# A change to a kernel

A Trainium2 kernel in Tile for eight cores. Each change is traced through the code before it is run; then its result is given, and at the end why.

## The inputs

From the reference program:

~~~python
kernel_name = 'mk_sandwich_d2_jaxref_r8_ad774d'
~~~

The reference program's inputs, by name, type and shape, before any split over the cores:

~~~text
L0_attn_hidden_states: bfloat16 [8, 256, 256]
L0_attn_w_qkv: bfloat16 [256, 768]
L0_attn_b_qkv: bfloat16 [768]
L0_attn_w_proj: bfloat16 [256, 256]
L0_attn_b_proj: bfloat16 [256]
L0_ffn_router_w: bfloat16 [256, 64]
L0_ffn_router_bias: bfloat16 [64]
L0_ffn_wg: bfloat16 [64, 256, 64]
L0_ffn_wu: bfloat16 [64, 256, 64]
L0_ffn_wd: bfloat16 [64, 64, 256]
L0_ffn_swg: bfloat16 [2, 256, 256]
L0_ffn_swu: bfloat16 [2, 256, 256]
L0_ffn_swd: bfloat16 [2, 256, 256]
L1_attn_W_in: bfloat16 [9248, 256]
L1_attn_conv_w: bfloat16 [512, 1, 4]
L1_attn_conv_b: bfloat16 [512]
L1_attn_A_log: bfloat16 [32]
L1_attn_D_param: bfloat16 [512]
L1_attn_dt_bias: bfloat16 [32]
L1_attn_W_out: bfloat16 [256, 512]
L1_ffn_W0: bfloat16 [1024, 256]
L1_ffn_bias0: bfloat16 [1024]
L1_ffn_W1: bfloat16 [256, 1024]
L1_ffn_bias1: bfloat16 [256]
~~~

## The kernel

This version passes the check below.

~~~python
import math
import numpy as np
import ml_dtypes
from concourse import mybir
import concourse.bass as bass
BF = mybir.dt.bfloat16
F32 = mybir.dt.float32
ACTF = mybir.ActivationFunctionType
ALU = mybir.AluOpType
AX = mybir.AxisListType
def input_shard_spec():
    return {"L0_attn_hidden_states": (("core_a", "core_b", "hbm"), None, None)}
def _consts():
    bf = ml_dtypes.bfloat16
    ident = np.eye(128, dtype=np.float32)
    q = np.arange(128)
    mask = np.where(q[None, :] <= q[:, None], 0.0, -1.0e30).astype(np.float32)
    rows = np.zeros((2, 1280), np.float32)
    rows[0, 0:256] = 1.0
    rows[1, 0:256] = np.arange(256)
    slopes = np.float32([2.0 ** (-0.5 * (i + 1)) for i in range(16)])
    for h in range(16):
        r = slopes[h]
        for s in range(3):
            v = np.float32(np.asarray(r, bf))
            rows[0, 256 + 32 * h + 17 + s] = v
            r = np.float32(r - v)
            rows[1, 768 + 32 * h + 17 + s] = 1.0
        rows[0, 768 + 32 * h + 16] = 1.0
    eh = np.zeros((128, 32), np.float32)
    for s in range(3):
        for h in range(32):
            eh[32 * s + h, h] = 1.0
    big = np.concatenate([ident, mask, eh], axis=1).astype(bf)
    rows = rows.astype(bf)
    tri = (q[:, None] <= q[None, :]).astype(np.float32)
    tri2 = (q[:, None] > q[None, :]).astype(np.float32)
    return big, rows, np.concatenate([tri, tri2], axis=1).astype(np.float32)
def kernel(tc, ins, outs):
    nc = tc.nc
    out = outs[0]
    PE, V, A, G = nc.tensor, nc.vector, nc.scalar, nc.gpsimd
    cb_np, row_np, tri_np = _consts()
    row_d = nc.inline_tensor(row_np, name="kconst_row")
    cb_d = nc.inline_tensor(cb_np, name="kconst_bf")
    tri_d = nc.inline_tensor(tri_np, name="kconst_f32")
    def bcast(ap1d, n):
        return bass.AP(tensor=ap1d.tensor, offset=ap1d.offset, ap=[[0, 128], [1, n]])
    from contextlib import ExitStack
    with ExitStack() as es:
        wp = es.enter_context(tc.tile_pool(name="wp", bufs=1))
        sp = es.enter_context(tc.tile_pool(name="sp", bufs=2))
        sm = es.enter_context(tc.tile_pool(name="sm", bufs=2))
        rot = es.enter_context(tc.tile_pool(name="rot", bufs=4))
        pw = es.enter_context(tc.tile_pool(name="pw", bufs=4, space=bass.MemoryType.PSUM))
        pp = es.enter_context(tc.tile_pool(name="pp", bufs=1, space=bass.MemoryType.PSUM))
        pa = es.enter_context(tc.tile_pool(name="pa", bufs=2, space=bass.MemoryType.PSUM))
        def wk(dt=F32):
            return pw.tile([128, 512 if dt == F32 else 1024], dt, name="wk", tag="wk")
        def pk(t, dt=F32):
            return pp.tile([128, 512 if dt == F32 else 1024], dt, name=f"pk{t}", tag=f"pk{t}")
        def acc():
            return pa.tile([128, 512], F32, name="acc", tag="acc")
        x_in = ins["L0_attn_hidden_states"]
        cst = wp.tile([128, 288], BF, name="cst")
        rowc = wp.tile([128, 1280], BF, name="rowc")
        bA = wp.tile([128, 1024], BF, name="bA")
        wqkv = wp.tile([128, 2, 768], BF, name="wqkv")
        va = wp.tile([128, 2, 16, 17], BF, name="va")
        mhalf = wp.tile([128, 1], F32, name="mhalf")
        bB = wp.tile([128, 1824], BF, name="bB")
        zer = wp.tile([128, 272], BF, name="zer")
        wqp = wp.tile([128, 2, 16, 32], BF, name="wqp", tag="at_wqp")
        wkp = wp.tile([128, 2, 16, 32], BF, name="wkp", tag="at_wkp")
        npads = [wp.tile([128, 512], BF, name=f"npad{t}") for t in range(2)]
        xball = wp.tile([128, 2, 256], BF, name="xball")
        xb = [xball[:, t, :] for t in range(2)]
        nc.sync.dma_start(out=xball[:], in_=x_in[0].rearrange("(t p) n -> p t n", t=2))
        nc.sync.dma_start(out=wqkv[:], in_=ins["L0_attn_w_qkv"].rearrange("(k p) n -> p k n", k=2))
        G.memset(mhalf[:], -0.5)
        G.memset(rowc[:], 0.0)
        V.memset(wkp[:], 0.0)
        V.memset(bA[:], 0.0)
        V.memset(wqp[:], 0.0)
        A.dma_start(out=cst[:], in_=cb_d[:, :])
        nc.sync.dma_start(out=rowc[0:2, :], in_=row_d[:, :])
        nc.sync.dma_start(out=bA[0:1, 0:768], in_=ins["L0_attn_b_qkv"].rearrange("(o n) -> o n", o=1))
        nc.sync.dma_start(out=bA[0:1, 768:1024], in_=ins["L0_attn_b_proj"].rearrange("(o n) -> o n", o=1))
        A.preload_act_table_set("natural_log_exp_and_others")
        V.memset(zer[:], 0.0)
        G.memset(bB[:], 0.0)
        ident, mask, eh = cst[:, 0:128], cst[:, 128:256], cst[:, 256:288]
        posrow, browq, browk = rowc[:, 0:256], rowc[:, 256:768], rowc[:, 768:1280]
        onesrow = rowc[:, 0:128]
        wproj = wp.tile([128, 2, 256], BF, name="wproj")
        nc.sync.dma_start(out=wproj[:], in_=ins["L0_attn_w_proj"].rearrange("(k p) n -> p k n", k=2))
        rw = wp.tile([128, 2, 64], BF, name="rw")
        nc.sync.dma_start(out=rw[:], in_=ins["L0_ffn_router_w"].rearrange("(p k) n -> p k n", k=2))
        rbias = wp.tile([128, 64], BF, name="rbias")
        nc.sync.dma_start(out=rbias[:], in_=bcast(ins["L0_ffn_router_bias"][:], 64))
        alog = wp.tile([128, 32], BF, name="alog")
        nc.sync.dma_start(out=alog[:], in_=bcast(ins["L1_attn_A_log"][:], 32))
        swg = wp.tile([128, 2, 2, 256], BF, name="swg")
        nc.sync.dma_start(out=swg[:], in_=ins["L0_ffn_swg"].rearrange("s (p k) f -> p s k f", k=2))
        swu = wp.tile([128, 2, 2, 256], BF, name="swu")
        nc.sync.dma_start(out=swu[:], in_=ins["L0_ffn_swu"].rearrange("s (p k) f -> p s k f", k=2))
        swd = wp.tile([128, 4, 256], BF, name="swd")
        nc.sync.dma_start(out=swd[:], in_=ins["L0_ffn_swd"].rearrange("s (m p) d -> p (s m) d", p=128))
        NCH = 8
        wg, wu, wd = [], [], []
        for c in range(NCH):
            a = wp.tile([128, 8, 2, 64], BF, name=f"wg{c}")
            nc.sync.dma_start(out=a[:], in_=ins["L0_ffn_wg"][8 * c:8 * c + 8].rearrange("e (p k) f -> p e k f", k=2))
            b = wp.tile([128, 8, 2, 64], BF, name=f"wu{c}")
            nc.sync.dma_start(out=b[:], in_=ins["L0_ffn_wu"][8 * c:8 * c + 8].rearrange("e (p k) f -> p e k f", k=2))
            d = wp.tile([128, 4, 256], BF, name=f"wd{c}")
            nc.sync.dma_start(out=d[:], in_=ins["L0_ffn_wd"][8 * c:8 * c + 8].rearrange("(m e) f d -> (e f) m d", e=2))
            wg.append(a)
            wu.append(b)
            wd.append(d)
        tri = wp.tile([128, 256], F32, name="tri")
        nc.sync.dma_start(out=tri[:], in_=tri_d[:, :])
        cw = wp.tile([128, 512, 4], BF, name="cw")
        nc.sync.dma_start(out=cw[:].rearrange("p a b -> p (a b)"), in_=bcast(ins["L1_attn_conv_w"][:, :, :].flatten(), 2048))
        Dbc = wp.tile([128, 512], BF, name="Dbc")
        nc.sync.dma_start(out=Dbc[:], in_=bcast(ins["L1_attn_D_param"][:], 512))
        for nm, o, n in (("L1_attn_conv_b", 0, 512), ("L1_attn_dt_bias", 512, 32), ("L1_ffn_bias0", 544, 1024), ("L1_ffn_bias1", 1568, 256)):
            nc.sync.dma_start(out=bB[0:1, o:o + n], in_=ins[nm].rearrange("(o n) -> o n", o=1))
        Win = ins["L1_attn_W_in"]
        wvT = wp.tile([128, 2, 512], BF, name="wvT")
        nc.sync.dma_start_transpose(out=wvT[:], in_=Win[0:512, :])
        wgtT = wp.tile([128, 2, 512], BF, name="wgtT")
        nc.sync.dma_start_transpose(out=wgtT[:], in_=Win[512:1024, :])
        wdtT = wp.tile([128, 2, 32], BF, name="wdtT")
        nc.sync.dma_start_transpose(out=wdtT[:], in_=Win[9216:9248, :])
        wBT, wCT = [], []
        for c in range(4):
            a = wp.tile([128, 2, 1024], BF, name=f"wBT{c}", tag=f"wBTt{c}")
            nc.sync.dma_start_transpose(out=a[:], in_=Win[1024 + 1024 * c:2048 + 1024 * c, :])
            b = wp.tile([128, 2, 1024], BF, name=f"wCT{c}")
            nc.sync.dma_start_transpose(out=b[:], in_=Win[5120 + 1024 * c:6144 + 1024 * c, :])
            wBT.append(a)
            wCT.append(b)
        woT = wp.tile([128, 4, 256], BF, name="woT")
        nc.sync.dma_start_transpose(out=woT[:], in_=ins["L1_attn_W_out"][:, :])
        w0T = []
        w1T = []
        for k in range(2):
            a = wp.tile([128, 1, 1024], BF, name=f"w0T{k}")
            nc.sync.dma_start_transpose(out=a[:], in_=ins["L1_ffn_W0"][:, 128 * k:128 * k + 128])
            w0T.append(a[:, 0, :])
            a = wp.tile([128, 4, 256], BF, name=f"w1T{k}")
            nc.sync.dma_start_transpose(out=a[:], in_=ins["L1_ffn_W1"][:, 512 * k:512 * k + 512])
            w1T.append(a)
        qT = wp.tile([128, 4, 256], BF, name="qT", tag="at_qT")
        kT = wp.tile([128, 4, 256], BF, name="kT", tag="at_kT")
        def rstd(mv):
            rs = sm.tile([128, 1], F32, name="rs", tag="rs", bufs=4)
            ve = sm.tile([128, 1], F32, name="ve", tag="ve", bufs=4)
            V.tensor_scalar(ve[:], mv[:, 1:2], 1e-5, None, op0=ALU.add)
            G.tensor_tensor(rs[:], ve[:], mhalf[:], op=ALU.pow)
            return rs
        def stats(src):
            st = sm.tile([128, 6], F32, name="st", tag="st", bufs=4)
            V.bn_stats(out=st[:], in_=src)
            mv = sm.tile([128, 2], F32, name="mv", tag="mv", bufs=4)
            V.bn_aggr(out=mv[:], in_=st[:])
            return mv, rstd(mv)
        def norm(src, dst):
            mv, rs = stats(src)
            V.tensor_scalar(dst, src, mv[:, 0:1], rs[:], op0=ALU.subtract, op1=ALU.mult)
        def post(y, xold, name):
            mv, rs = stats(y)
            tmp = sp.tile([128, 256], F32, name="lnt", tag="lnt")
            V.tensor_scalar(tmp[:], y, mv[:, 0:1], None, op0=ALU.subtract)
            xn = sp.tile([128, 256], F32, name=name, tag=name)
            V.scalar_tensor_tensor(xn[:], tmp[:], rs[:], xold, op0=ALU.mult, op1=ALU.add)
            return xn
        def transT(t, src_aps, dst, eng):
            ps = pk(t, BF)
            n = len(src_aps)
            for i, s in enumerate(src_aps):
                PE.transpose(ps[:, 128 * i:128 * i + 128], s, ident)
            o = ps[:, 0:128 * n].rearrange("p (k n) -> p k n", k=n)
            if eng is A:
                A.copy(dst, o)
            else:
                V.tensor_copy(dst, o)
        def v4(ps):
            return ps[:].rearrange("p (a b) -> p a b", a=4)
        wj = wp.tile([128, 4, 2, 512], BF, name="wj")
        aexp = wp.tile([128, 32], F32, name="aexp")
        def attn(t):
            T = slice(128 * t, 128 * t + 128)
            def banks(diag, lhs, rhs):
                bks = [wk() for _ in range(4)]
                if diag:
                    for i in range(4):
                        PE.matmul(v4(bks[i]), lhs, rhs.rearrange("p (o n) -> p o n", o=1).broadcast_to([128, 4, 128]), start=True, stop=True)
                return bks
            if t == 0:
                b1 = banks(True, ident, mask)
            xn = sp.tile([128, 256], BF, name="xn1", tag="xn", bufs=3)
            mv, rs = stats(xb[t])
            yield
            V.tensor_scalar(xn[:], xb[t], mv[:, 0:1], rs[:], op0=ALU.subtract, op1=ALU.mult)
            xT = sp.tile([128, 2, 128], BF, name="x1T", tag="xT", bufs=4)
            transT(t, [xn[:, 0:128], xn[:, 128:256]], xT[:], V)
            yield
            for (w, br, dst) in ((wkp, browk, kT), (wqp, browq, qT)):
                ps = pk(0 if w is wkp else 1)
                for m in range(4):
                    o = ps[:, 128 * m:128 * m + 128]
                    for k in range(2):
                        PE.matmul(o, w[:, k, 4 * m:4 * m + 4, :], xT[:, k, :], start=(k == 0), stop=False)
                    PE.matmul(o, br[:, 128 * m:128 * m + 128], posrow[:, T], start=False, stop=True)
                A.copy(dst[:, :, T], v4(ps))
                yield
            mx = []
            for kt in range(t + 1):
                K = slice(128 * kt, 128 * kt + 128)
                nm = sm.tile([128, 4, 4], F32, name="nm", tag="nm")
                bks = b1 if t == 0 else banks(kt == t, ident, mask)
                for i in range(4):
                    for m in range(4):
                        R = slice(32 * i, 32 * i + 32)
                        PE.matmul(bks[i][:, 128 * m:128 * m + 128], qT[R, m, T], kT[R, m, K], start=(kt != t), stop=True, skip_group_check=True)
                for i in range(4):
                    V.tensor_reduce(nm[:, :, i], v4(bks[i]), axis=AX.X, op=ALU.max, negate=True)
                mx.append(nm)
                yield
            ps = pk(t)
            for k in range(2):
                PE.matmul(ps[:, 0:256], xT[:, k, :], wqkv[:, k, 512:768], start=(k == 0), stop=False)
            PE.matmul(ps[:, 0:256], onesrow, bA[:, 512:768], start=False, stop=True)
            A.copy(va[:, t, :, 0:16], ps[:, 0:256].rearrange("p (h d) -> p h d", h=16))
            npad = npads[t]
            dst = npad[:].rearrange("p (a b) -> p a b", a=16)[:, :, 16]
            if t == 0:
                V.tensor_copy(dst, mx[0][:].rearrange("p a b -> p (a b)"))
            else:
                V.tensor_tensor(dst, mx[0][:].rearrange("p a b -> p (a b)"), mx[1][:].rearrange("p a b -> p (a b)"), op=ALU.min)
            ps = pk(t, BF)
            for m in range(4):
                PE.transpose(ps[:, 128 * m:128 * m + 128], npad[:, 128 * m:128 * m + 128], ident)
            q2 = sp.tile([128, 4, 128], BF, name="q2", tag="w1k", bufs=4)
            V.tensor_tensor(q2[:], qT[:, :, T], ps[:, 0:512].rearrange("p (a b) -> p a b", a=4), op=ALU.add)
            yield
            av = acc()
            PE.matmul(av[:, 0:272], ident, zer[:], start=True, stop=True, skip_group_check=True)
            for kt in range(t + 1):
                K = slice(128 * kt, 128 * kt + 128)
                bks = banks(kt == t, mask, ident)
                for i in range(4):
                    for m in range(4):
                        R = slice(32 * i, 32 * i + 32)
                        PE.matmul(bks[i][:, 128 * m:128 * m + 128], kT[R, m, K], q2[R, m, :], start=(kt != t), stop=True, skip_group_check=True)
                for i in range(4):
                    p = rot.tile([128, 4, 128], BF, name="P", tag="P", bufs=5)
                    A.activation(p[:], v4(bks[i]), ACTF.Exp)
                    for m in range(4):
                        h = 4 * m + i
                        PE.matmul(av[:, 17 * h:17 * h + 17], p[:, m, :], va[:, kt, h, :], start=False, stop=True, skip_group_check=True)
                yield
            av3 = av[:, 0:272].rearrange("p (h d) -> p h d", h=16)
            ri = sm.tile([128, 16], F32, name="ri", tag="ri")
            V.reciprocal(ri[:], av3[:, :, 16])
            at = sp.tile([128, 256], BF, name="at", tag="at")
            V.tensor_tensor(at[:].rearrange("p (h d) -> p h d", h=16), av3[:, :, 0:16], ri[:].rearrange("p (h o) -> p h o", o=1).broadcast_to([128, 16, 16]), op=ALU.mult)
            aT = sp.tile([128, 2, 128], BF, name="aT", tag="xT", bufs=4)
            transT(t, [at[:, 0:128], at[:, 128:256]], aT[:], V)
            yield
            y = pk(t)
            for k in range(2):
                PE.matmul(y[:, 0:256], aT[:, k, :], wproj[:, k, :], start=(k == 0), stop=False)
            PE.matmul(y[:, 0:256], onesrow, bA[:, 768:1024], start=False, stop=True)
            X1[t] = post(y[:, 0:256], xb[t], "x1")
            yield
        def moe(t):
            x1 = X1[t]
            xn = sp.tile([128, 256], BF, name="xn2", tag="xn", bufs=3)
            norm(x1[:], xn[:])
            xn_k = xn[:].rearrange("p (n k) -> p k n", k=2)
            xT = sp.tile([128, 2, 128], BF, name="x2T", tag="xT", bufs=4)
            transT(t, [xn_k[:, 0, :], xn_k[:, 1, :]], xT[:], V)
            yield
            lg = pk(t)
            for k in range(2):
                PE.matmul(lg[:, 0:64], xT[:, k, :], rw[:, k, :], start=(k == 0), stop=(k == 1))
            sel = sm.tile([128, 64], F32, name="sel", tag="sel")
            V.tensor_tensor(sel[:], lg[:, 0:64], rbias[:], op=ALU.add)
            m8 = sm.tile([128, 8], F32, name="m8", tag="m8")
            V.max(m8[:], sel[:])
            nmx = sm.tile([128, 1], F32, name="nmx", tag="nmx")
            V.tensor_reduce(nmx[:], lg[:, 0:64], axis=AX.X, op=ALU.max, negate=True)
            ee = sm.tile([128, 64], F32, name="ee", tag="ee")
            A.activation(ee[:], lg[:, 0:64], ACTF.Exp, bias=nmx[:])
            em = sm.tile([128, 64], F32, name="em", tag="em")
            ssum = sm.tile([128, 1], F32, name="ssum", tag="ssum")
            V.scalar_tensor_tensor(em[:], sel[:], m8[:, 3:4], ee[:], op0=ALU.is_ge, op1=ALU.mult, accum_out=ssum[:])
            rsum = sm.tile([128, 1], F32, name="rsum", tag="rsum")
            V.reciprocal(rsum[:], ssum[:])
            cmb = sm.tile([128, 64], F32, name="cmb", tag="cmb")
            V.tensor_scalar(cmb[:], em[:], rsum[:], None, op0=ALU.mult)
            yield
            y = acc()
            order = [NCH] + list(range(NCH))
            hs = {}
            for ci in range(NCH + 2):
                if ci <= NCH:
                    c = order[ci]
                    g, u = wk(), wk()
                    for (ps, w, sw) in ((g, wg, swg), (u, wu, swu)):
                        for k in range(2):
                            rhs = w[c][:, :, k, :] if c < NCH else sw[:, :, k, :]
                            PE.matmul(ps[:], xT[:, k, :], rhs, start=(k == 0), stop=(k == 1))
                    sg = rot.tile([128, 512], BF, name="sg", tag="ra0")
                    A.activation(sg[:], g[:], ACTF.Silu)
                    gu = rot.tile([128, 512], BF, name="gu", tag="rb")
                    V.tensor_tensor(gu[:], sg[:], u[:], op=ALU.mult)
                    if c < NCH:
                        h = rot.tile([128, 512], BF, name="h", tag="rc")
                        G.tensor_tensor(h[:].rearrange("p (e f) -> p e f", e=8), gu[:].rearrange("p (e f) -> p e f", e=8), cmb[:, 8 * c:8 * c + 8].rearrange("p (e o) -> p e o", o=1).broadcast_to([128, 8, 64]), op=ALU.mult)
                    else:
                        h = gu
                    hs[ci] = h
                if ci > 0:
                    c = order[ci - 1]
                    h = hs.pop(ci - 1)
                    hT = rot.tile([128, 4, 128], BF, name="hT", tag="P", bufs=5)
                    transT(t, [h[:, 128 * j:128 * j + 128] for j in range(4)], hT[:], A if ci % 2 else V)
                    for j in range(4):
                        rhs = wd[c][:, j, :] if c < NCH else swd[:, j, :]
                        PE.matmul(y[:, 0:256], hT[:, j, :], rhs, start=(ci == 1 and j == 0), stop=(ci == NCH + 1 and j == 3))
                if t == 0 and 2 <= ci:
                    j, k = (ci - 2) // 2, (ci - 2) % 2
                    G.tensor_tensor(wj[:, j, k, :], wvT[:, k, :], cw[:, :, j], op=ALU.mult)
                yield
            X2[t] = post(y[:, 0:256], x1[:], "x2")
            yield
        x3T = wp.tile([128, 2, 259], BF, name="x3T")
        BT0 = [wp.tile([128, 8, 128], BF, name=f"BT0_{i}", tag=f"at_{n}") for i, n in enumerate(("wqp", "wkp", "qT", "kT"))]
        mst = {}
        c3s = [wp.tile([128, 128], BF, name=f"c3_{t}") for t in range(2)]
        def mamba(t):
            x2 = X2[t]
            xn = sp.tile([128, 256], BF, name="xn3", tag="xn", bufs=3)
            norm(x2[:], xn[:])
            o0 = 3 + 128 * t
            transT(t, [xn[:, 0:128], xn[:, 128:256]], x3T[:, :, o0:o0 + 128], V)
            xt = [x3T[:, k, o0:o0 + 128] for k in range(2)]
            yield
            vps = wk()
            for j in range(4):
                for k in range(2):
                    PE.matmul(vps[:], x3T[:, k, 128 * t + j:128 * t + j + 128], wj[:, j, k, :], start=(j == 0 and k == 0), stop=False)
            PE.matmul(vps[:], onesrow, bB[:, 0:512], start=False, stop=True)
            val = sp.tile([128, 512], BF, name="val", tag="val")
            gps = wk()
            for k in range(2):
                PE.matmul(gps[:], xt[k], wgtT[:, k, :], start=(k == 0), stop=(k == 1))
            gate = sp.tile([128, 512], BF, name="gate", tag="gate")
            dps = pk(t)
            for k in range(2):
                PE.matmul(dps[:, 0:32], xt[k], wdtT[:, k, :], start=(k == 0), stop=False)
            PE.matmul(dps[:, 0:32], onesrow, bB[:, 512:544], start=False, stop=True)
            A.activation(val[:], vps[:], ACTF.Silu)
            A.activation(gate[:], gps[:], ACTF.Silu)
            ab = sm.tile([128, 32], F32, name="ab", tag="ab")
            A.activation(ab[:], dps[:, 0:32], ACTF.Abs)
            yield
            stt = {}
            def proj(g):
                c, o = g // 2, 512 * (g % 2)
                bp, cp = wk(), wk()
                for (ps, w) in ((bp, wBT), (cp, wCT)):
                    for j in range(4):
                        for k in range(2):
                            PE.matmul(ps[:, 128 * j:128 * j + 128], w[c][:, k, o + 128 * j:o + 128 * j + 128], xt[k], start=(k == 0), stop=(k == 1))
                if t == 0:
                    BT = BT0[g // 2][:, 4 * (g % 2):4 * (g % 2) + 4, :]
                else:
                    BT = rot.tile([128, 4, 128], BF, name="BT", tag="BT", bufs=3)[:]
                A.copy(BT, v4(bp))
                CT = rot.tile([128, 4, 128], BF, name="CT", tag=f"ra{t}", bufs=4 - t)
                A.copy(CT[:], v4(cp))
                stt[g] = (BT, CT)
            A.preload_act_table_set("natural_log_exp_and_others")
            e1 = sm.tile([128, 32], F32, name="e1", tag="e1")
            A.activation(e1[:], ab[:], ACTF.Exp, scale=-1.0)
            proj(0)
            l1 = sm.tile([128, 32], F32, name="l1", tag="l1")
            A.activation(l1[:], e1[:], ACTF.Ln, bias=1.0)
            dt = sm.tile([128, 32], F32, name="dt", tag="dt")
            V.scalar_tensor_tensor(dt[:], dps[:, 0:32], 0.0, l1[:], op0=ALU.max, op1=ALU.add)
            ld = sm.tile([128, 32], F32, name="ld", tag="ld")
            V.scalar_tensor_tensor(ld[:], dt[:], -1.0, aexp[:], op0=ALU.mult, op1=ALU.mult)
            yield
            cps = pk(t)
            PE.matmul(cps[:, 0:32], tri[:, 0:128], ld[:], start=True, stop=True)
            PE.matmul(cps[:, 32:64], tri[:, 128:256], ld[:], start=True, stop=True)
            cum = sm.tile([128, 64], F32, name="cum", tag="cum")
            V.tensor_copy(cum[:], cps[:, 0:64])
            c3 = c3s[t]
            V.tensor_copy(c3[:, 0:32], cum[:, 0:32])
            r1 = sm.tile([128, 32], F32, name="r1", tag="r1")
            V.tensor_tensor(r1[:], cum[:, 0:32], c3[:, 0:32], op=ALU.subtract)
            V.tensor_copy(c3[:, 32:64], r1[:])
            V.tensor_tensor(c3[:, 64:96], r1[:], c3[:, 32:64], op=ALU.subtract)
            cT = sp.tile([128, 1, 128], BF, name="cumT", tag="cumT")
            transT(t, [c3[:]], cT[:], V)
            cms = {}
            def cmask(g):
                cm = rot.tile([128, 4, 128], F32, name="cm", tag="cm", bufs=2)
                G.affine_select(cm[:], cum[:, 4 * g:4 * g + 4].rearrange("p (h o) -> p h o", o=1).broadcast_to([128, 4, 128]), [[0, 4], [1, 128]], ALU.is_ge, 1.0e30, base=0, channel_multiplier=-1)
                cms[g] = cm
            if t == 0:
                cmask(0)
            proj(1)
            dv = sp.tile([128, 512], BF, name="dv", tag="w1k", bufs=4)
            G.tensor_tensor(dv[:], val[:], Dbc[:], op=ALU.mult)
            if t == 0:
                cmask(1)
                es0 = sm.tile([128, 32], F32, name="es0", tag="es0")
                A.activation(es0[:], cum[:, 32:64], ACTF.Exp)
                vs = wp.tile([128, 512], BF, name="vs")
                V.tensor_tensor(vs[:].rearrange("p (h d) -> p h d", h=32), val[:].rearrange("p (h d) -> p h d", h=32), es0[:].rearrange("p (h o) -> p h o", o=1).broadcast_to([128, 32, 16]), op=ALU.mult)
                mst["vs"] = vs
            else:
                ec = sm.tile([128, 32], F32, name="ec", tag="ec")
                A.activation(ec[:], cum[:, 0:32], ACTF.Exp)
            yield
            if t == 1:
                cmask(0)
                cmask(1)
            Y = acc()
            PE.matmul(Y[:], ident, dv[:], start=True, stop=True, skip_group_check=True)
            if t == 1:
                Yo = acc()
                PE.matmul(Yo[:], ident, zer[:, 0:1].broadcast_to([128, 512]), start=True, stop=True, skip_group_check=True)
            Ls = {}
            yTs = []
            def half(q):
                C = slice(256 * q, 256 * q + 256)
                yg = sp.tile([128, 256], BF, name="yg", tag="yg")
                if t == 0:
                    V.tensor_tensor(yg[:], Y[:, C], gate[:, C], op=ALU.mult)
                else:
                    y1 = sp.tile([128, 256], F32, name="y1", tag="y1", bufs=1)
                    V.tensor_tensor(y1[:].rearrange("p (h d) -> p h d", h=16), Yo[:, C].rearrange("p (h d) -> p h d", h=16), ec[:, 16 * q:16 * q + 16].rearrange("p (h o) -> p h o", o=1).broadcast_to([128, 16, 16]), op=ALU.mult)
                    y2 = sp.tile([128, 256], F32, name="y2", tag="y2", bufs=1)
                    V.tensor_tensor(y2[:], Y[:, C], y1[:], op=ALU.add)
                    V.tensor_tensor(yg[:], y2[:], gate[:, C], op=ALU.mult)
                yT = sp.tile([128, 2, 128], BF, name="yT", tag="yT", bufs=4)
                transT(t, [yg[:, 0:128], yg[:, 128:256]], yT[:], V)
                yTs.append(yT)
            for gi in range(9):
                if gi < 8:
                    g = gi
                    db = pk(t)
                    for j in range(4):
                        h = 4 * g + j
                        PE.matmul(db[:, 128 * j:128 * j + 128], eh[:, h:h + 1].broadcast_to([128, 128]), cT[:, 0, :], start=True, stop=True)
                    df = rot.tile([128, 4, 128], F32, name="df", tag="df", bufs=2)
                    V.tensor_tensor(df[:], v4(db), cms.pop(g)[:], op=ALU.subtract)
                    if g + 2 < 8:
                        cmask(g + 2)
                    L = rot.tile([128, 4, 128], BF, name="L", tag="rb")
                    A.activation(L[:], df[:], ACTF.Exp)
                    Ls[g] = L
                if gi > 0:
                    g = gi - 1
                    BT, CT = stt.pop(g)
                    L = Ls.pop(g)
                    cbp = wk()
                    for j in range(4):
                        PE.matmul(cbp[:, 128 * j:128 * j + 128], BT[:, j, :], CT[:, j, :], start=True, stop=True)
                    M = rot.tile([128, 4, 128], BF, name="M", tag="P", bufs=5)
                    V.tensor_tensor(M[:], v4(cbp), L[:], op=ALU.mult)
                    if t == 1:
                        cop = wk()
                        for j in range(4):
                            PE.matmul(cop[:, 128 * j:128 * j + 128], BT0[g // 2][:, 4 * (g % 2) + j, :], CT[:, j, :], start=True, stop=True)
                        Mo = rot.tile([128, 4, 128], BF, name="Mo", tag="rc")
                        if g % 4 == 3:
                            A.copy(Mo[:], v4(cop))
                        else:
                            V.tensor_copy(Mo[:], v4(cop))
                    for j in range(4):
                        h = 4 * g + j
                        PE.matmul(Y[:, 16 * h:16 * h + 16], M[:, j, :], val[:, 16 * h:16 * h + 16], start=False, stop=True, skip_group_check=True)
                    if t == 1:
                        for j in range(4):
                            h = 4 * g + j
                            PE.matmul(Yo[:, 16 * h:16 * h + 16], Mo[:, j, :], mst["vs"][:, 16 * h:16 * h + 16], start=False, stop=True, skip_group_check=True)
                if gi + 2 < 8:
                    proj(gi + 2)
                if gi in (4, 8):
                    half(gi // 4 - 1)
                yield
            yo = pk(t)
            for i in range(4):
                PE.matmul(yo[:, 0:256], yTs[i // 2][:, i % 2, :], woT[:, i, :], start=(i == 0), stop=(i == 3))
            X3[t] = post(yo[:, 0:256], x2[:], "x3")
            yield
        every = [wp.tile([128, 8, 256], BF, name=f"every{t}", tag=f"wBTt{t}") for t in range(2)]
        mine = wp.tile([128, 2, 256], BF, name="mine")
        def ffn(t):
            x3 = X3[t]
            xn = sp.tile([128, 256], BF, name="xn4", tag="xn", bufs=3)
            norm(x3[:], xn[:])
            xT = sp.tile([128, 2, 128], BF, name="x4T", tag="xT", bufs=4)
            transT(t, [xn[:, 0:128], xn[:, 128:256]], xT[:], V)
            hT = []
            for g in range(2):
                yield
                ps = pk(t)
                for j in range(4):
                    n = 4 * g + j
                    o = ps[:, 128 * j:128 * j + 128]
                    for k in range(2):
                        PE.matmul(o, w0T[k][:, 128 * n:128 * n + 128], xT[:, k, :], start=(k == 0), stop=False)
                    PE.matmul(o, bB[:, 544 + 128 * n:544 + 128 * n + 128], onesrow, start=False, stop=True)
                hh = rot.tile([128, 4, 128], BF, name="hT", tag="P", bufs=5)
                A.activation(hh[:], v4(ps), ACTF.Gelu)
                hT.append(hh)
            yield
            y = pk(t)
            for n in range(8):
                PE.matmul(y[:, 0:256], hT[n // 4][:, n % 4, :], w1T[n // 4][:, n % 4, :], start=(n == 0), stop=False)
            PE.matmul(y[:, 0:256], onesrow, bB[:, 1568:1824], start=False, stop=True)
            mv, rs = stats(y[:, 0:256])
            tmp = sp.tile([128, 256], F32, name="lnt", tag="lnt")
            V.tensor_scalar(tmp[:], y[:, 0:256], mv[:, 0:1], None, op0=ALU.subtract)
            V.scalar_tensor_tensor(mine[:, t, :], tmp[:], rs[:], x3[:], op0=ALU.mult, op1=ALU.add)
            yield
        X1, X2, X3 = {}, {}, {}
        def run(g, n=1000):
            for _ in range(n):
                if next(g, "end") == "end":
                    return
        gens = {"a": [attn(0), attn(1)], "m": [moe(0), moe(1)], "s": [mamba(0), mamba(1)], "f": [ffn(0), ffn(1)]}
        def go(spec):
            for w in spec.split():
                run(gens[w[0]]["AB".index(w[1])], int(w[2:] or 1))
        ET = mybir.EngineType
        with tc.manual_schedule(engines={ET.Activation, ET.Pool, ET.DVE}):
            go("aA1 aB1 aA1")
            for k in range(2):
                V.tensor_copy(wkp[:, k, :, 0:16], wqkv[:, k, 256:512].rearrange("p (h d) -> p h d", h=16))
                A.mul(wqp[:, k, :, 0:16], wqkv[:, k, 0:256].rearrange("p (h d) -> p h d", h=16), 1.0 / 16.0)
            V.tensor_copy(browk[0:1].rearrange("p (h c) -> p h c", h=16)[:, :, 0:16], bA[0:1, 256:512].rearrange("p (h d) -> p h d", h=16))
            A.mul(browq[0:1].rearrange("p (h c) -> p h c", h=16)[:, :, 0:16], bA[0:1, 0:256].rearrange("p (h d) -> p h d", h=16), 1.0 / 16.0)
            G.memset(va[:], 1.0)
            for t in range(2):
                G.memset(npads[t][:], 0.0)
            G.memset(x3T[:, :, 0:3], 0.0)
            for t in range(2):
                G.memset(c3s[t][:, 96:128], 0.0)
            A.activation(aexp[:], alog[:], ACTF.Exp)
            go("aB1 aA2 aB1")
        with tc.manual_schedule(engines={ET.Activation, ET.Pool}):
            go("aA1 aB1 aA2 aB1 aA1 aB1 aA1 mA1 aB1 mA1 aB1 mA1 aB1 mA1 aB1 mA1 aB1 mB1 mA1 mB1")
            go("mA1 mB1 mA1 mB1 mA1 mB1 mA1 mB1 mA1 mB1 mA1 mB1 mA9 mB1 sA1 mB1 mB1 sA1 mB1 mB9")
            go("sA1 sB1 sA2 sB1 sA2 sB1 sA1 sB1 sA9")
            go("sB7 fA1 sB1 fA1 sB9 fA9 fB9")
        with tc.collective(replica_groups=[list(range(8))], shared_outs=[every[0][:], every[1][:]], sems=2) as cc:
            s0, s1 = cc.sems
            for t, s in ((0, s0), (1, s1)):
                cc.remote_dma_broadcast_einops(every[t][:], mine[:, t], remote_sem=s, repeat="R p f -> S p R f")
            for t, s in ((0, s0), (1, s1)):
                cc.wait_inc(s, 16, acquire=[every[t][:]])
        for t in range(2):
            nc.sync.dma_start(out=out[:, 128 * t:128 * t + 128, :].rearrange("r p f -> p r f"), in_=every[t][:])
~~~

## The check

Each version is built for the chip and then run in the instruction-level simulator with its race detector on. The run must end, and the outputs must be finite and agree with the reference within bounds. A version can fail by a data race, a semaphore race, a deadlock, NaN or inf, wrong values, a read of memory that it has not written, or a refusal by the build. The simulator fills memory that was never written with NaN and refuses most reads of bytes that still belong to an earlier tile. Tile gives a tile its slot at its first write; tiles of one tag take their slots in the order in which the code first writes them, while other ready work may be reordered; a deadlock over slots is found when the kernel is built.

## Change 1, to the kernel above

~~~diff
--- before.py
+++ after.py
@@ -30,7 +30,7 @@
     eh = np.zeros((128, 32), np.float32)
     for s in range(3):
         for h in range(32):
-            eh[32 * s + h, h] = 1.0
+            eh[(0, 64, 96)[s] + h, h] = 1.0
     big = np.concatenate([ident, mask, eh], axis=1).astype(bf)
     rows = rows.astype(bf)
     tri = (q[:, None] <= q[None, :]).astype(np.float32)
@@ -86,7 +86,7 @@
         nc.sync.dma_start(out=rowc[0:2, :], in_=row_d[:, :])
         nc.sync.dma_start(out=bA[0:1, 0:768], in_=ins["L0_attn_b_qkv"].rearrange("(o n) -> o n", o=1))
         nc.sync.dma_start(out=bA[0:1, 768:1024], in_=ins["L0_attn_b_proj"].rearrange("(o n) -> o n", o=1))
-        A.preload_act_table_set("natural_log_exp_and_others")
+        A.preload_act_table_set("exp_and_others")
         V.memset(zer[:], 0.0)
         G.memset(bB[:], 0.0)
         ident, mask, eh = cst[:, 0:128], cst[:, 128:256], cst[:, 256:288]
@@ -107,6 +107,7 @@
         swd = wp.tile([128, 4, 256], BF, name="swd")
         nc.sync.dma_start(out=swd[:], in_=ins["L0_ffn_swd"].rearrange("s (m p) d -> p (s m) d", p=128))
         NCH = 8
+        NTANH = 5
         wg, wu, wd = [], [], []
         for c in range(NCH):
             a = wp.tile([128, 8, 2, 64], BF, name=f"wg{c}")
@@ -315,9 +316,15 @@
                             rhs = w[c][:, :, k, :] if c < NCH else sw[:, :, k, :]
                             PE.matmul(ps[:], xT[:, k, :], rhs, start=(k == 0), stop=(k == 1))
                     sg = rot.tile([128, 512], BF, name="sg", tag="ra0")
-                    A.activation(sg[:], g[:], ACTF.Silu)
                     gu = rot.tile([128, 512], BF, name="gu", tag="rb")
-                    V.tensor_tensor(gu[:], sg[:], u[:], op=ALU.mult)
+                    if t == 0 and ci < NTANH:
+                        th = rot.tile([128, 512], F32, name="th", tag="df", bufs=2)
+                        A.activation(th[:], g[:], ACTF.Tanh, scale=0.5)
+                        V.scalar_tensor_tensor(sg[:], th[:], 1.0, g[:], op0=ALU.add, op1=ALU.mult)
+                        V.scalar_tensor_tensor(gu[:], sg[:], 0.5, u[:], op0=ALU.mult, op1=ALU.mult)
+                    else:
+                        A.activation(sg[:], g[:], ACTF.Silu)
+                        V.tensor_tensor(gu[:], sg[:], u[:], op=ALU.mult)
                     if c < NCH:
                         h = rot.tile([128, 512], BF, name="h", tag="rc")
                         G.tensor_tensor(h[:].rearrange("p (e f) -> p e f", e=8), gu[:].rearrange("p (e f) -> p e f", e=8), cmb[:, 8 * c:8 * c + 8].rearrange("p (e o) -> p e o", o=1).broadcast_to([128, 8, 64]), op=ALU.mult)
@@ -332,7 +339,7 @@
                     for j in range(4):
                         rhs = wd[c][:, j, :] if c < NCH else swd[:, j, :]
                         PE.matmul(y[:, 0:256], hT[:, j, :], rhs, start=(ci == 1 and j == 0), stop=(ci == NCH + 1 and j == 3))
-                if t == 0 and 2 <= ci:
+                if t == 1 and 2 <= ci:
                     j, k = (ci - 2) // 2, (ci - 2) % 2
                     G.tensor_tensor(wj[:, j, k, :], wvT[:, k, :], cw[:, :, j], op=ALU.mult)
                 yield
@@ -350,6 +357,12 @@
             transT(t, [xn[:, 0:128], xn[:, 128:256]], x3T[:, :, o0:o0 + 128], V)
             xt = [x3T[:, k, o0:o0 + 128] for k in range(2)]
             yield
+            dps = pk(t)
+            for k in range(2):
+                PE.matmul(dps[:, 0:32], xt[k], wdtT[:, k, :], start=(k == 0), stop=False)
+            PE.matmul(dps[:, 0:32], onesrow, bB[:, 512:544], start=False, stop=True)
+            ab = sm.tile([128, 32], F32, name="ab", tag="ab")
+            A.activation(ab[:], dps[:, 0:32], ACTF.Abs)
             vps = wk()
             for j in range(4):
                 for k in range(2):
@@ -360,14 +373,8 @@
             for k in range(2):
                 PE.matmul(gps[:], xt[k], wgtT[:, k, :], start=(k == 0), stop=(k == 1))
             gate = sp.tile([128, 512], BF, name="gate", tag="gate")
-            dps = pk(t)
-            for k in range(2):
-                PE.matmul(dps[:, 0:32], xt[k], wdtT[:, k, :], start=(k == 0), stop=False)
-            PE.matmul(dps[:, 0:32], onesrow, bB[:, 512:544], start=False, stop=True)
             A.activation(val[:], vps[:], ACTF.Silu)
             A.activation(gate[:], gps[:], ACTF.Silu)
-            ab = sm.tile([128, 32], F32, name="ab", tag="ab")
-            A.activation(ab[:], dps[:, 0:32], ACTF.Abs)
             yield
             stt = {}
             def proj(g):
@@ -393,22 +400,21 @@
             A.activation(l1[:], e1[:], ACTF.Ln, bias=1.0)
             dt = sm.tile([128, 32], F32, name="dt", tag="dt")
             V.scalar_tensor_tensor(dt[:], dps[:, 0:32], 0.0, l1[:], op0=ALU.max, op1=ALU.add)
-            ld = sm.tile([128, 32], F32, name="ld", tag="ld")
-            V.scalar_tensor_tensor(ld[:], dt[:], -1.0, aexp[:], op0=ALU.mult, op1=ALU.mult)
-            yield
+            ld = sm.tile([128, 4, 32], F32, name="ld", tag="ld")
+            V.scalar_tensor_tensor(ld[:], dt[:].rearrange("p (o h) -> p o h", o=1).broadcast_to([128, 4, 32]), -1.0, aexp[:].rearrange("p (o h) -> p o h", o=1).broadcast_to([128, 4, 32]), op0=ALU.mult, op1=ALU.mult)
             cps = pk(t)
-            PE.matmul(cps[:, 0:32], tri[:, 0:128], ld[:], start=True, stop=True)
-            PE.matmul(cps[:, 32:64], tri[:, 128:256], ld[:], start=True, stop=True)
+            PE.matmul(cps[:, 128:256], ld[:].rearrange("p a h -> p (a h)"), tri[:, 0:128], start=True, stop=True)
+            PE.matmul(cps[:, 0:32], tri[:, 0:128], ld[:, 0, :], start=True, stop=True)
+            PE.matmul(cps[:, 32:64], tri[:, 128:256], ld[:, 0, :], start=True, stop=True)
+            c3 = c3s[t]
+            V.tensor_copy(c3[:], cps[:, 128:256])
+            r1 = sm.tile([128, 128], F32, name="r1", tag="r1", bufs=1)
+            V.tensor_tensor(r1[64:128, :], cps[64:128, 128:256], c3[64:128, :], op=ALU.subtract)
             cum = sm.tile([128, 64], F32, name="cum", tag="cum")
             V.tensor_copy(cum[:], cps[:, 0:64])
-            c3 = c3s[t]
-            V.tensor_copy(c3[:, 0:32], cum[:, 0:32])
-            r1 = sm.tile([128, 32], F32, name="r1", tag="r1")
-            V.tensor_tensor(r1[:], cum[:, 0:32], c3[:, 0:32], op=ALU.subtract)
-            V.tensor_copy(c3[:, 32:64], r1[:])
-            V.tensor_tensor(c3[:, 64:96], r1[:], c3[:, 32:64], op=ALU.subtract)
-            cT = sp.tile([128, 1, 128], BF, name="cumT", tag="cumT")
-            transT(t, [c3[:]], cT[:], V)
+            V.tensor_copy(c3[64:128, :], r1[64:128, :])
+            V.tensor_tensor(c3[96:128, :], r1[96:128, :], c3[96:128, :], op=ALU.subtract)
+            yield
             cms = {}
             def cmask(g):
                 cm = rot.tile([128, 4, 128], F32, name="cm", tag="cm", bufs=2)
@@ -460,7 +466,7 @@
                     db = pk(t)
                     for j in range(4):
                         h = 4 * g + j
-                        PE.matmul(db[:, 128 * j:128 * j + 128], eh[:, h:h + 1].broadcast_to([128, 128]), cT[:, 0, :], start=True, stop=True)
+                        PE.matmul(db[:, 128 * j:128 * j + 128], eh[:, h:h + 1].broadcast_to([128, 128]), c3[:], start=True, stop=True)
                     df = rot.tile([128, 4, 128], F32, name="df", tag="df", bufs=2)
                     V.tensor_tensor(df[:], v4(db), cms.pop(g)[:], op=ALU.subtract)
                     if g + 2 < 8:
@@ -498,6 +504,7 @@
                 if gi in (4, 8):
                     half(gi // 4 - 1)
                 yield
+            yield
             yo = pk(t)
             for i in range(4):
                 PE.matmul(yo[:, 0:256], yTs[i // 2][:, i % 2, :], woT[:, i, :], start=(i == 0), stop=(i == 3))
@@ -555,15 +562,14 @@
             for t in range(2):
                 G.memset(npads[t][:], 0.0)
             G.memset(x3T[:, :, 0:3], 0.0)
-            for t in range(2):
-                G.memset(c3s[t][:, 96:128], 0.0)
             A.activation(aexp[:], alog[:], ACTF.Exp)
             go("aB1 aA2 aB1")
         with tc.manual_schedule(engines={ET.Activation, ET.Pool}):
-            go("aA1 aB1 aA2 aB1 aA1 aB1 aA1 mA1 aB1 mA1 aB1 mA1 aB1 mA1 aB1 mA1 aB1 mB1 mA1 mB1")
-            go("mA1 mB1 mA1 mB1 mA1 mB1 mA1 mB1 mA1 mB1 mA1 mB1 mA9 mB1 sA1 mB1 mB1 sA1 mB1 mB9")
-            go("sA1 sB1 sA2 sB1 sA2 sB1 sA1 sB1 sA9")
-            go("sB7 fA1 sB1 fA1 sB9 fA9 fB9")
+            go("aA1 aB1 aA2 aB1 aA1 aB1 aA1 mA1 aB1 mA2 aB1 mA1 aB1 mA1 aB1 mA1 aB1 mA1 mB2 mA1 mB1")
+            go("mA1 mB1 mA1 mB1 mA1 mB1 mA1 mB1 mA9 mB1 sA1 mB1 sA1 mB1 sA1")
+        with tc.manual_schedule(engines={ET.Activation}):
+            go("mB1 sA1 mB9")
+            go("sA1 sB1 sA1 sB1 sA1 sB1 sA1 sB1 sA6 sB1 sA1 sB2 sA9 sB5 fA1 sB2 fA9 sB9 fB9")
         with tc.collective(replica_groups=[list(range(8))], shared_outs=[every[0][:], every[1][:]], sems=2) as cc:
             s0, s1 = cc.sems
             for t, s in ((0, s0), (1, s1)):
~~~

### Trace

1. The diff, hunk by hunk.
 - `eh`: the three row groups of ones move from partitions 0, 32, 64 to 0, 64, 96.
 - Table preload: the name becomes `exp_and_others`.
 - `NTANH = 5`: a new Python constant.
 - `moe`: for `t == 0 and ci < NTANH`, Silu becomes Tanh plus two V instructions. The new tile `th` is F32 [128,512], pool `rot`, tag `df`, bufs 2.
 - `moe`: the writes of `wj` move from `t == 0` to `t == 1`.
 - `mamba`: the `dps` matmuls and the Abs move ahead of `vps`; `pk(t)` is involved.
 - `mamba`: `ld` becomes [128,4,32]. `cps` gets columns 128:256. `c3` is built without a transpose, `r1` becomes [128,128] with bufs 1, and `cT` goes. One yield moves.
 - The `db` matmul reads `c3[:]` in place of `cT`.
 - One more yield before `yo`.
 - The memsets of `c3s` are removed and the `go` strings rewritten. Pool leaves manual order in a new third block.

2. `eh` with the new `c3`. `cps[:, 128:256]` has the stationary `ld` of 4x32 columns, so output row 32a+h holds the cumulative sum of head h, once for each a. `V.tensor_copy(c3[:], cps[:, 128:256])` puts the bf16 high part on all 128 partitions. `r1[64:128]` is the remainder, and `c3[64:128]` becomes its bf16 value. `c3[96:128]` becomes r1 minus that value. So 0:32 is high, 64:96 middle, 96:128 low, and 32:64 a duplicate high that `eh` multiplies by zero. The three `eh` ones at h, 64+h, 96+h select exactly those parts. This agrees.

3. Are the removed `c3s` memsets missed? The full copy to `c3[:]` writes all partitions and columns before `db` reads them. `r1` is written only on 64:128 and read only on 64:128 and 96:128. Closed.

4. Operand legality of those lines. `r1[64:128]` reads one PSUM and one SBUF input, both starting at 64. The last subtract has two SBUF inputs starting at 96, the same quadrant. The Trainium skill allows a VectorE instruction one PSUM tensor input and warns about SBUF inputs in different quadrants; neither limit is crossed. The three `cps` matmuls each have start and stop set and write disjoint columns, so clearing the bits of the bank harms no open sum.

5. Tanh path. 0.5·g·(1+tanh(g/2)) equals g·sigmoid(g). `sg` holds (th+1)·g, and `gu` holds 0.5·sg·u. Each V instruction has one PSUM input, g or u. `th` is 2048 bytes per partition, the same as `df`, so the tag does not grow. The last reader of each `th` is the V line immediately after it, so slots come back. Tanh is in `exp_and_others` by the skill's table of sets. Closed.

6. `dps` moved up. Tag `pk0` or `pk1` has one slot. The order in mamba is the transpose of `xn`, then `dps`, then `cps`. The last readers of `dps` are Abs and the `dt` line, and `dt` precedes `cps` in code. No instruction between needs a later `pk(t)`. Closed.

7. `wj` moved. The writer is `G.tensor_tensor(wj[:, j, k, :], wvT[:, k, :], cw[:, :, j], op=ALU.mult)` under `if t == 1 and 2 <= ci`. The reader is in `mamba`: `PE.matmul(vps[:], x3T[...], wj[:, j, k, :], ...)` for j 0..3 and k 0..1. Question: has moe(1) traced all eight writes before mamba(0) traces its reads?

8. Steps of each generator. In `moe`, step 1 ends after the transpose and step 2 after `cmb`. Steps 3 to 12 are ci 0 to 9, and step 13 is `post`. The `wj` writes therefore sit in steps 5 to 12: step 5 writes (0,0), step 9 (ci 6) writes (2,0), step 10 writes (2,1), step 11 (3,0), step 12 (3,1). In `mamba`, step 1 ends after the transpose into `x3T`, and step 2 contains `dps`, `vps`, `gps`.

9. Count of moe(1) in the new strings. The first line ends `mA1 mB2 mA1 mB1`, so mB stands at 3. The second line has four `mA1 mB1` pairs, giving 7, then `mA9 mB1`, giving 8. Then `sA1` is mamba(0) step 1, `mB1` gives 9, and `sA1` is mamba(0) step 2. Then `mB1` gives 10 and `sA1` is step 3. The third block runs `mB1` (11), `sA1`, and `mB9` (12, 13).

10. Is mamba(0) step 2 really at that place? `sA` occurs nowhere earlier; the first line has only a and m entries. `run` calls `next` once per count, so the second `sA1` runs from the first yield to the second, through all eight `vps` matmuls that read `wj`. At that time moe(1) has run nine steps, ci 0 to 6.

11. State of `wj` there: (0,0), (0,1), (1,0), (1,1), (2,0) are written. Blocks (2,1), (3,0), (3,1) are not. `wj` has its own tag in `wp` with bufs 1, and no memset or DMA names it. The matmuls for j=2,k=1 and j=3,k=0,1 therefore read 512 bf16 columns each that nobody has written. The later G writes follow those reads in code, so dependency tracking makes them wait for the reads rather than feed them.

12. Can reordering rescue it? Pool is in manual order in that block, and any engine's reordering keeps dependencies taken from code order, where read precedes write. mamba(0) is the first reader; mamba(1) reads `wj` after all eight writes. The old condition `t == 0` finished all writes at mA step 12, ahead of any `sA`; the new schedule has nothing in that place.

13. Remaining places. X1, X2 and X3 are set before use: mA step 13 precedes the first `sA1`, and `mB9` precedes the first `sB1`. `sA6 sB1 sA1 sB2 sA9` and `sB5 fA1` reach mamba(0) step 15 before `fA1`. `BT0` and `mst["vs"]` come from mamba(0) at or before the uses in mamba(1), by the same interleaving. No earlier fault appears.

14. Weighing. The `wj` read in mamba(0) is certain on every schedule, since it follows from trace order. The simulator fills unwritten memory with NaN, so the three unwritten blocks hold NaN. The first event is the read of never-written bytes itself. The forecast is a failure by a read of unwritten memory, with NaN as the neighbouring label.

Verdict before the run: it reads memory that it has not written, or goes out of bounds (chance of passing: 3 in 100).

### Result

The version read memory that it had not written, or went out of bounds.

~~~text
concourse.bass_interp.WorkerFailure: Worker process crashed during simulation: 1 (exit code 1), 2 (exit code 1), 3 (exit code 1), 4 (exit code 1), 5 (exit code 1), 6 (exit code 1), 7 (exit code 1), 8 (exit code 1)
Worker 1 raised RuntimeError: Attempt to read data for sbuf tensor wj_248 (id: 71) accessed memory that's uninitialized
(The other workers' errors are in this exception's `raised`, and on stderr.)
~~~

## Why change 1 failed

Another version passed the same check. Against the failing version:

~~~diff
--- before.py
+++ after.py
@@ -109,7 +109,13 @@
         NCH = 8
         NTANH = 5
         wg, wu, wd = [], [], []
+        Win = ins["L1_attn_W_in"]
+        cw = wp.tile([128, 512, 4], BF, name="cw")
+        wvT = wp.tile([128, 2, 512], BF, name="wvT")
         for c in range(NCH):
+            if c == 3:
+                nc.sync.dma_start(out=cw[:].rearrange("p a b -> p (a b)"), in_=bcast(ins["L1_attn_conv_w"][:, :, :].flatten(), 2048))
+                nc.sync.dma_start_transpose(out=wvT[:], in_=Win[0:512, :])
             a = wp.tile([128, 8, 2, 64], BF, name=f"wg{c}")
             nc.sync.dma_start(out=a[:], in_=ins["L0_ffn_wg"][8 * c:8 * c + 8].rearrange("e (p k) f -> p e k f", k=2))
             b = wp.tile([128, 8, 2, 64], BF, name=f"wu{c}")
@@ -121,15 +127,10 @@
             wd.append(d)
         tri = wp.tile([128, 256], F32, name="tri")
         nc.sync.dma_start(out=tri[:], in_=tri_d[:, :])
-        cw = wp.tile([128, 512, 4], BF, name="cw")
-        nc.sync.dma_start(out=cw[:].rearrange("p a b -> p (a b)"), in_=bcast(ins["L1_attn_conv_w"][:, :, :].flatten(), 2048))
         Dbc = wp.tile([128, 512], BF, name="Dbc")
         nc.sync.dma_start(out=Dbc[:], in_=bcast(ins["L1_attn_D_param"][:], 512))
         for nm, o, n in (("L1_attn_conv_b", 0, 512), ("L1_attn_dt_bias", 512, 32), ("L1_ffn_bias0", 544, 1024), ("L1_ffn_bias1", 1568, 256)):
             nc.sync.dma_start(out=bB[0:1, o:o + n], in_=ins[nm].rearrange("(o n) -> o n", o=1))
-        Win = ins["L1_attn_W_in"]
-        wvT = wp.tile([128, 2, 512], BF, name="wvT")
-        nc.sync.dma_start_transpose(out=wvT[:], in_=Win[0:512, :])
         wgtT = wp.tile([128, 2, 512], BF, name="wgtT")
         nc.sync.dma_start_transpose(out=wgtT[:], in_=Win[512:1024, :])
         wdtT = wp.tile([128, 2, 32], BF, name="wdtT")
@@ -339,7 +340,7 @@
                     for j in range(4):
                         rhs = wd[c][:, j, :] if c < NCH else swd[:, j, :]
                         PE.matmul(y[:, 0:256], hT[:, j, :], rhs, start=(ci == 1 and j == 0), stop=(ci == NCH + 1 and j == 3))
-                if t == 1 and 2 <= ci:
+                if t == 0 and 2 <= ci:
                     j, k = (ci - 2) // 2, (ci - 2) % 2
                     G.tensor_tensor(wj[:, j, k, :], wvT[:, k, :], cw[:, :, j], op=ALU.mult)
                 yield
~~~

The message names `wj_248` as read while uninitialized, but not the instruction that read it. The code has only one reader of `wj`: the `vps` matmul loop in `mamba`. Change 1 moved the only writer, `G.tensor_tensor(wj[:, j, k, :], ...)`, from `t == 0` to `t == 1`, while the schedule, like the original one, runs part of moe(1) alongside mamba(0).

moe writes `wj` at ci 2 to 9, which are its steps 5 to 12. When the second `sA1` runs mamba(0) step 2, the `mB` counts add up to nine. moe(1) has therefore traced ci 0 to 6, five of the eight blocks. `wj[:, 2, 1, :]`, `wj[:, 3, 0, :]` and `wj[:, 3, 1, :]` have no writer yet, while `vps` reads all eight. Dependencies follow code order, so the later writes must wait for the read and cannot feed it. The rule that decides, no read before the first write, is the simulator's, confirmed by the message; the order comes from the code.

The same `vps` reads stand in the original kernel, where `t == 0` traced all eight writes in moe(0), before any `sA`. The repair restores that condition and cures the fault; moving the `cw` and `wvT` loads earlier changes only when those operands arrive.

On a chip mamba(0) would sum whatever bytes SBUF held there into `val`, so it is harmed too; not run.

The trace in hindsight. The forecast was right, by the real cause. Steps 7 to 11 decided it: the writes lie at moe steps 5 to 12, and nine steps of moe(1) precede the `vps` reads, leaving three blocks unwritten. A recount of the `mA`, `mB` and `sA` entries gives the same numbers. The result settles which event comes first, left as a ranking in step 14: the read is refused before any NaN is reported. The repaired version, which keeps the Tanh path, the transposed `ld` and the new `c3`, passes the simulator, in agreement with steps 2 to 6. No step rested on left-out lines.

To carry over. When the writes of a shared tile move to another generator in an interleaved schedule, count the steps each generator has run in the `go` strings when the first reader is traced, and require every block it reads to be written by then.
